# A change to a kernel

A Trainium2 kernel in raw Bass. Each change is traced through the code before it is run; then its result is given, and at the end why.

## The inputs

The reference program's inputs, by name, type and shape:

~~~text
L0_attn_a_x: float32 [8, 256, 128]
L0_attn_a_Wr: float32 [128, 128]
L0_attn_a_Wk: float32 [128, 128]
L0_attn_a_Wv: float32 [128, 128]
L0_attn_a_Wo: float32 [128, 128]
L0_attn_a_decay: float32 [128]
L0_attn_a_ln_w: float32 [128]
L0_attn_b_rotation_params: float32 [16, 8]
L0_attn_b_entangle_params: float32 [16, 8]
L0_ffn_gate_w: float32 [128, 8]
L0_ffn_gate_b: float32 [8]
L0_ffn_w1: float32 [8, 128, 256]
L0_ffn_b1: float32 [8, 256]
L0_ffn_w2: float32 [8, 256, 128]
L0_ffn_b2: float32 [8, 128]
L1_attn_a_time_decay: float32 [16, 1]
L1_attn_a_time_first: float32 [16, 1]
L1_attn_a_time_mix: float32 [1, 1, 128]
L1_attn_a_Wk: float32 [128, 128]
L1_attn_a_Wv: float32 [128, 128]
L1_attn_a_Wr: float32 [128, 128]
L1_attn_a_Wo: float32 [128, 128]
L1_attn_b_A_log: float32 [128, 16]
L1_attn_b_W_xdt: float32 [64, 128]
L1_attn_b_b_xdt: float32 [64]
L1_attn_b_W_dt: float32 [128, 64]
L1_attn_b_b_dt: float32 [128]
L1_attn_b_W_B: float32 [16, 128]
L1_attn_b_b_B: float32 [16]
L1_attn_b_W_C: float32 [16, 128]
L1_attn_b_b_C: float32 [16]
L1_attn_b_D: float32 [128]
L1_ffn_gamma: float32 [128]
L1_ffn_beta: float32 [128]
L1_ffn_w_q: float32 [2048, 128]
L1_ffn_keys: float32 [8, 32, 2, 128]
L1_ffn_key_in: float32 [1024, 128]
L1_ffn_key_out: float32 [1024, 128]
~~~

## The kernel

This version passes the check below. Parts that the changes do not touch are left out, as marked.

~~~python
import concourse.bass as bass
from concourse import mybir
from contextlib import ExitStack
F32 = mybir.dt.float32
F32R = mybir.dt.float32r
BF16 = mybir.dt.bfloat16
F16 = mybir.dt.float16
U32 = mybir.dt.uint32
ALU = mybir.AluOpType
ACT = mybir.ActivationFunctionType
AX = mybir.AxisListType
B, T, D = 8, 256, 128
N = B * T
NT = N // 128
CW = 512
NC = N // CW
BPC = CW // T
HEADS, HD = 16, 8
E, HID, TOPE = 8, 256, 2
HT = HID // 128
NS, DTR = 16, 64
PH, NK = 8, 32
TOPK = 8
NE = NK * NK
RING = 4
ET = NE // 128
LN_EPS, RMS_EPS, BN_EPS = 1e-5, 1e-6, 1e-5
W_STEP, W_ROWS = 32, 96
SPLITS = 7
(V_ROT, V_ENT, V_MIX, V_BDT, V_D, V_GAMMA, V_BETA, V_BXDT, V_BBC) = range(9)
def chunk(c, w=CW):
# ... lines 32 to 36 left out
class Norm:
# ... lines 38 to 63 left out
    def act(self, e, after=lambda c: None):
# ... lines 65 to 73 left out
        for c in range(NC):
# ... lines 75 to 82 left out
            e.activation(k.rstd[:, c % 2, :], k.logv[:, c % 2, :], ACT.Exp,
# ... lines 84 to 110 left out
    def sb(name, shape, dt=F32):
        return made(nc.sbuf_tensor(f"{name}_{k.stage}", shape, dt))
    def sem(name):
        sems.append(nc.alloc_semaphore(name=f"{name}_{k.stage}"))
        return sems[-1]
    return ctx, sb, sem
def load_the_rest(e, t, k, raw):
# ... lines 118 to 137 left out
    e.dma_start(row(V_BBC, 4 * NS, NS), t["L1_attn_b_b_B"].rearrange("(a n) -> a n", a=1)).then_inc(raw.small_loaded, 16)
    e.dma_start(row(V_BBC, 5 * NS, NS), t["L1_attn_b_b_C"].rearrange("(a n) -> a n", a=1)).then_inc(raw.small_loaded, 16)
# ... lines 140 to 142 left out
    e.dma_start(raw.small[0:NS, 3, :], t["L1_attn_b_W_B"]).then_inc(raw.small_loaded, 16)
    e.dma_start(raw.small[NS:2 * NS, 3, :], t["L1_attn_b_W_C"]).then_inc(raw.small_loaded, 16)
# ... lines 145 to 162 left out
def copy_groups(e, engine, k, groups, which, packed, done):
    for g in which:
# ... lines 165 to 169 left out
        if engine == "scalar":
            e.activation(dst, src, ACT.Copy).then_inc(done, 1)
        else:
            e.tensor_copy(dst, src).then_inc(done, 1)
def setup(nc, k, t, raw):
    ctx, sb, sem = phase(nc, k)
    with ctx:
# ... lines 177 to 181 left out
        with nc.Block() as block:
# ... lines 183 to 198 left out
            def _(e):
                e.memset(k.ident[:, :], 0.0).then_inc(filled, 1)
                e.memset(k.mean[:, :], 1.0 / D).then_inc(filled, 1)
                e.wait_ge(filled, 2)
                e.affine_select(out=k.ident[:, :], in_=k.ident[:, :], compare_op=ALU.not_equal, fill=1.0,
# ... lines 204 to 211 left out
                e.tensor_tensor(k.centre[:, :], k.ident[:, :], k.mean[:, :], ALU.subtract).then_inc(const, 1)
# ... lines 213 to 217 left out
            def _(e):
                e.wait_ge(const, 1)
                for c in range(NC):
                    e.wait_ge(load_x[c], 16)
                    for j in range(4):
                        mm = e.transpose(k.bank[c][:, j * 128:(j + 1) * 128], xin[:, 4 * c + j, :], k.ident[:, :])
# ... lines 224 to 227 left out
def prepare(nc, k, raw):
    ctx, sb, sem = phase(nc, k)
    with ctx:
# ... lines 231 to 238 left out
        with nc.Block() as block:
# ... lines 240 to 246 left out
            def _(e):
                e.wait_ge(raw.keys_loaded, 16 * 4)
                e.wait_ge(raw.w_loaded, 16 * 4)
                for g in range(len(groups)):
# ... lines 251 to 253 left out
                    for j in range(4):
                        mm = e.transpose(k.bank[g][:, j * 128:(j + 1) * 128], sources[g][j], k.ident[:, :])
# ... lines 256 to 264 left out
            def _(e):
                copy_groups(e, "scalar", k, groups, range(1, len(groups), 2), packed, copied_act)
                e.wait_ge(multiplied, 1)
                e.activation(k.M[:, :], k.bank[7][:, :], ACT.Copy).then_inc(copied_act, 1)
# ... lines 269 to 279 left out
def store(nc, k, out):
    ctx, sb, sem = phase(nc, k)
    with ctx:
# ... lines 283 to 285 left out
        with nc.Block() as block:
            @block.tensor
            def _(e):
                for c in range(NC):
                    for j in range(4):
                        mm = e.transpose(k.bank[c][:, j * 128:(j + 1) * 128],
                                         k.xT[:, (4 * c + j) * 128:(4 * c + j + 1) * 128], k.ident[:, :])
# ... lines 293 to 305 left out
def decay_attention(nc, k, t, raw):
    ctx, sb, sem = phase(nc, k)
    with ctx:
        ln = Norm(k, sem, "a0")
        dec = sb("dec", [128, 1])
        keep = sb("keep", [128, CW])
        scale = sb("scale", [128, T])
        first = sb("first", [128, T])
        clipm = sb("clipm", [128, CW])
        ksb, sr, y, ysq = sb("ksb", [128, N]), sb("sr", [128, N]), sb("y", [128, N]), sb("ysq", [128, N])
        kv = sb("kv", [128, 2, CW])
        kvm = sb("kvm", [128, 2, CW])
        state = sb("state", [128, 2, CW])
        rst2, yn = sb("rst2", [128, 2, CW]), sb("yn", [128, 2, CW])
# ... lines 320 to 323 left out
        with nc.Block() as block:
# ... lines 325 to 333 left out
            def _(e):
                ln.pe(e)
                e.wait_ge(raw.w0_loaded, 16 * 6)
                for j in range(4):
                    e.transpose(k.bank[7][:, j * 128:(j + 1) * 128], raw.w0[:, j, :], k.ident[:, :])
                e.transpose(k.bank[6][:, 0:2], raw.vec0[:, :], k.ident[0:2, 0:2]).then_inc(w_turned, 1)
# ... lines 340 to 361 left out
            def _(e):
# ... lines 363 to 365 left out
                for c in range(NC):
                    e.wait_ge(proj, 3 * c + 1)
                    e.activation(ksb[:, chunk(c)], k.bank[5][:, :], ACT.Copy).then_inc(k_ready, 1)
# ... lines 369 to 374 left out
                for c in range(NC):
# ... lines 376 to 381 left out
                    e.activation(rst2[:, c % 2, :], k.logv[:, c % 2, :], ACT.Exp, scale=-0.5).then_inc(rs_ready, 1)
            @block.vector
            def _(e):
# ... lines 385 to 399 left out
                e.tensor_tensor_scan(scale[:, :], keep[:, 0:T], first[:, :], 0.0, ALU.mult, ALU.add).then_inc(prep, 1)
                e.wait_ge(prep, 6)
                for b in range(BPC):
                    e.tensor_scalar(clipm[:, b * T:(b + 1) * T], scale[:, :], 1e10, 1.0, ALU.mult, ALU.min).then_inc(prep, 1)
                    e.memset(keep[:, b * T:b * T + 1], 0.0).then_inc(prep, 1)
# ... lines 405 to 429 left out
def mixture(nc, k):
    ctx, sb, sem = phase(nc, k)
    with ctx:
        ln = Norm(k, sem, "moe")
        top, shifted, ex = sb("top", [128, NT]), sb("shifted", [128, NT, E]), sb("ex", [128, NT, E])
        total, best = sb("total", [128, NT]), sb("best", [128, NT, 8])
# ... lines 436 to 441 left out
        pick = sb("pick", [W_ROWS, E, 128], BF16)
# ... lines 443 to 445 left out
        h = sb("h", [128, E, HT, CW])
        hh, hl = sb("hh", [128, RING, HT, CW], F32R), sb("hl", [128, RING, HT, CW], F32R)
        zeroed, logits, g, ex_ready, split = sem("zeroed"), sem("logits"), sem("gate_step"), sem("ex_ready"), sem("split")
        turned, turned_act, turned_dve = sem("turned"), sem("turned_act"), sem("turned_dve")
        hidden, h_ready, w_mm, hw_ready = sem("hidden"), sem("h_ready"), sem("w_mm"), sem("hw_ready")
# ... lines 451 to 456 left out
        def wait(e, s, v):
            if not (isinstance(v, int) and v <= 0):
                e.wait_ge(s, v)
# ... lines 460 to 466 left out
        with nc.Block() as block:
            @block.gpsimd
            def _(e):
                e.memset(part[:, :, :], 0.0).then_inc(zeroed, 1)
                e.wait_ge(zeroed, 1)
                e.memset(pick[:, :, :], 0.0).then_inc(zeroed, 1)
                for s in range(3):
                    e.wait_ge(zeroed, s + 2)
                    e.affine_select(out=pick[:, :, :], in_=pick[:, :, :], compare_op=ALU.not_equal, fill=1.0,
# ... lines 476 to 479 left out
            def _(e):
# ... lines 481 to 487 left out
                def first(c, x):
                    for s in range(HT):
                        j = x * HT + s
                        wait(e, h_ready, c * JT + (j - 3))
# ... lines 492 to 495 left out
                        product(e, k.bank[j % 4][:, :], w, [a[:, bass.ds(c * CW, CW)] for a in (zh, zl)]).then_inc(hidden, 1)
                def turn(c):
                    wait(e, turned_act, c)
                    wait(e, turned_dve, c)
                    for q in range(4):
                        mm = e.transpose(k.bank[TURN][0:W_ROWS, q * 128:(q + 1) * 128], part[:, 4 * c + q, :], k.ident[:, :])
                    mm.then_inc(turned, 1)
                def spread(c, x):
                    wait(e, hw_ready, (c * E + x - 1) * HT)
                    e.matmul(k.bank[W0 + x % 2][:, :], pick[:, x, :], partT16[:, bass.ds(c * CW, CW)],
                             start=True, stop=True).then_inc(w_mm, 1)
                def second(c, x):
                    if x == 0:
                        wait(e, x_done, c)
                        e.matmul(k.bank[SUM][:, :], k.b2[:, :], partT[:, bass.ds(c * CW, CW)], start=True, stop=False)
                    for s in range(HT):
                        wait(e, hh_ready, c * JT + x * HT + s + 1)
                        wait(e, hl_ready, c * JT + x * HT + s + 1)
                        mm = product(e, k.bank[SUM][:, :], [a[:, x, s, :] for a in (k.w2h, k.w2l)],
                                     [a[:, x % RING, s, :] for a in (hh, hl)], start=False, stop=(x == E - 1 and s == HT - 1))
# ... lines 516 to 518 left out
                for t in range(NT):
                    mm = e.transpose(k.bank[W0][:, t * E:(t + 1) * E], gate[:, t * 128:(t + 1) * 128], k.ident[0:E, 0:E])
# ... lines 521 to 546 left out
            def _(e):
                ln.act(e)
                def relu(c, x):
                    for s in range(HT):
# ... lines 551 to 553 left out
                        e.activation(h[:, x, s, :], k.bank[j % 4][:, :], ACT.Relu,
                                     bias=k.b1[:, j:j + 1]).then_inc(h_ready, 1)
                def round_high(c, x):
                    for s in range(HT):
                        wait(e, hw_ready, c * JT + x * HT + s + 1)
                        wait(e, expert_done, c * E + (x - 3))
                        e.activation(hh[:, x % RING, s, :], h[:, x, s, :], ACT.Copy).then_inc(hh_ready, 1)
                def turned_out(c):
                    e.wait_ge(turned, c + 1)
                    e.activation(partT16[:, chunk(c)], k.bank[TURN][0:W_ROWS, :], ACT.Copy).then_inc(turned_act, 1)
# ... lines 564 to 569 left out
                e.activation(ex[:, :, :], shifted[:, :, :], ACT.Exp).then_inc(ex_ready, 1)
# ... lines 571 to 584 left out
            def _(e):
# ... lines 586 to 599 left out
                e.tensor_reduce(total[:, :], ex[:, :, :], AX.X, ALU.add).then_inc(g, 1)
                e.wait_ge(g, 3)
                e.reciprocal(total[:, :], total[:, :]).then_inc(g, 1)
                e.wait_ge(g, 4)
                e.tensor_tensor(ex[:, :, :], ex[:, :, :], along(total[:, :], E), ALU.mult).then_inc(g, 1)
# ... lines 605 to 637 left out
                def add(c):
                    e.wait_ge(expert_done, (c + 1) * E)
                    e.tensor_tensor(k.xT[:, bass.ds(c * CW, CW)], k.bank[SUM][:, :], k.xT[:, bass.ds(c * CW, CW)],
                                    ALU.add).then_inc(x_done, 1)
                def body(c):
                    for x in range(E):
                        wait(e, w_mm, c * E + x + 1)
                        for s in range(HT):
                            wait(e, h_ready, c * JT + x * HT + s + 1)
                            e.tensor_tensor(h[:, x, s, :], k.bank[W0 + x % 2][:, :], h[:, x, s, :],
                                            ALU.mult).then_inc(hw_ready, 1)
                        for s in range(HT):
                            wait(e, hh_ready, c * JT + x * HT + s + 1)
                            wait(e, expert_done, c * E + (x - 3))
                            e.tensor_tensor(hl[:, x % RING, s, :], h[:, x, s, :], hh[:, x % RING, s, :],
# ... lines 653 to 674 left out
def head_attention(nc, k):
    ctx, sb, sem = phase(nc, k)
    with ctx:
        ln = Norm(k, sem, "hd")
        q = sb("q", [128, 2, CW])
        rest = sb("rest", [128, 2, CW])
        parts = sb("parts", [128, NC, 2, 3, CW], BF16)
        kept = nc.dram_tensor("attention_parts", (2, HEADS, PARTS, HD, N), BF16, kind="Internal").ap()
        slots = sb("slots", [128, SLOTS, 2, HALF, T], BF16)
        V = sb("V", [128, NT, HEADS, HD + 1])
        m = sb("m", [128, 2, HEADS])
        negm, nrest = sb("negm", [HEADS, T]), sb("nrest", [HEADS, T])
        mparts = sb("mparts", [HEADS, 2, MAX_ROWS, T], BF16)
        P = sb("P", [128, 2, 2, 2, T])
        Vh = sb("Vh", [128, 2, 2, HEADS, CB])
        both = sb("both", [128, 2, T])
# ... lines 691 to 704 left out
        def wait(e, s, v):
            if not (isinstance(v, int) and v <= 0):
                e.wait_ge(s, v)
        with nc.Block() as block:
            @block.sync
            def _(e):
                def keep_first():
                    for part, ready in enumerate((hi_ready, mid_ready, lo_ready)):
                        e.wait_ge(ready, 2)
                        for w in range(2):
                            e.dma_start(kept[w, :, part if w == 0 else PARTS - 1 - part, :, chunk(0)],
                                        parts[:, 0, w, part, :]).then_inc(parts_kept[0], 16)
                def load(b):
                    u = b % SLOTS
                    for a in range(2):
                        for w in range(2):
                            for to, part, n in RUNS_OF_PARTS[w]:
                                e.dma_start(slots[64 * a + to * HD:64 * a + (to + n) * HD, u, w, :, :],
                                            kept[w, HALF * a:HALF * (a + 1), part:part + n, :, b * T:(b + 1) * T]
# ... lines 724 to 751 left out
            def _(e):
# ... lines 753 to 756 left out
                for c in range(NC):
                    for w in range(2):
                        n = 2 * c + w
                        e.wait_ge(mid_ready, n + 1)
                        e.tensor_tensor(parts[:, c, w, 2, :], rest[:, n % 2, :], parts[:, c, w, 1, :],
# ... lines 762 to 775 left out
            def _(e):
                def high(n):
# ... lines 778 to 780 left out
                    e.activation(parts[:, c, w, 0, :], src, ACT.Copy).then_inc(hi_ready, 1)
                def mid(n):
                    e.wait_ge(rest_ready, n + 1)
                    e.activation(parts[:, n // 2, n % 2, 1, :], rest[:, n % 2, :], ACT.Copy).then_inc(mid_ready, 1)
                def values_out(c):
                    e.wait_ge(v_turned, c + 1)
                    e.activation(V[:, 4 * c:4 * c + 4, :, 0:HD].rearrange("p t h d -> p (t h) d"),
                                 k.bank[4 + c % 2].rearrange("p (a d) -> p a d", d=HD), ACT.Copy).then_inc(v_ready, 1)
                def keep(c):
                    e.wait_ge(lo_ready, 2 * (c + 1))
                    for w in range(2):
                        for part in range(PARTS):
                            e.dma_start(kept[w, :, part if w == 0 else PARTS - 1 - part, :, chunk(c)],
                                        parts[:, c, w, part, :]).then_inc(parts_kept[c], 16)
# ... lines 795 to 812 left out
                def both_out(b):
                    e.wait_ge(pv_group, (b + 1) * G2)
                    wait(e, both_turned, b)
                    e.activation(both[:, :, :], k.bank[6].rearrange("p (r t) -> p r t", r=2),
                                 ACT.Copy).then_inc(both_ready, 1)
                def step(b, u):
                    for g in range(G2):
# ... lines 820 to 823 left out
                        e.activation(P[:, g % 2, :, :, :].rearrange("p a j t -> p (a j t)"),
                                     k.psum[:, 2 + 2 * (g % 2):4 + 2 * (g % 2), :].rearrange("p a n -> p (a n)"),
                                     ACT.Exp).then_inc(p_ready, 1)
# ... lines 827 to 829 left out
            def _(e):
                ln.pe(e)
                for c in range(NC):
# ... lines 833 to 835 left out
                    for j in range(4):
                        mm = e.transpose(k.bank[4 + c % 2][:, j * 128:(j + 1) * 128],
                                         k.zT[:, (4 * c + j) * 128:(4 * c + j + 1) * 128], k.ident[:, :])
                    mm.then_inc(v_turned, 1)
                e.wait_ge(v_ready, NC)
                def scores_for_max(b, n):
# ... lines 842 to 845 left out
                    for x in range(2):
                        mm = e.matmul(k.bank[a][:, x * T:(x + 1) * T],
# ... lines 848 to 850 left out
                def turn_max(b):
                    wait(e, max_ready, (b + 1) * G1)
                    wait(e, x_done, b - AHEAD)
                    for s in range(2):
                        mm = e.transpose(k.bank[7][0:HEADS, s * 128:(s + 1) * 128], m[:, s, :], k.ident[:, :])
                    mm.then_inc(mt_ready, 1)
                def scores(b, g):
# ... lines 858 to 861 left out
                    for j in range(2):
                        for a in range(2):
                            rows = slice(64 * a, 64 * a + QK_ROWS + MAX_ROWS)
                            mm = e.matmul(k.psum[:, 2 + 2 * (g % 2) + a, j * T:(j + 1) * T],
# ... lines 866 to 868 left out
                def values(b, u, g):
# ... lines 870 to 873 left out
                    for j in range(2):
                        for a in range(2):
                            h = head(g, a)
                            c = h // 2
                            mm = e.matmul(k.bank[6][c * CB:(c + 1) * CB, a * T:(a + 1) * T], Vh[:, u, j, HALF * a + h, :],
                                          P[:, g % 2, a, j, :], start=(g % 4 == 0 and j == 0), stop=(g % 4 == 3 and j == 1))
                    mm.then_inc(pv_group, 1)
                def turn_both(b):
# ... lines 882 to 884 left out
                    for i in range(2):
                        for r in range(2):
                            mm = e.transpose(k.bank[7][:, (2 * i + r) * 128:(2 * i + r + 1) * 128],
                                             both[:, r, i * 128:(i + 1) * 128], k.ident[:, :])
                    mm.then_inc(both_turned, 1)
                def turn_out(b):
                    wait(e, o_ready, b + 1)
                    for i in range(2):
                        mm = e.transpose(k.bank[7][:, i * 128:(i + 1) * 128], o[:, i, :], k.ident[:, :])
# ... lines 894 to 923 left out
            def _(e):
# ... lines 925 to 930 left out
                def rests(c):
                    for w in range(2):
# ... lines 933 to 938 left out
                        e.tensor_tensor(rest[:, n % 2, :], src, parts[:, c, w, 0, :], ALU.subtract).then_inc(rest_ready, 1)
# ... lines 940 to 950 left out
                def maxima(b, u, between):
# ... lines 952 to 962 left out
                    e.tensor_scalar(negm[:, :], k.bank[7][0:HEADS, 0:T], -1.0, None, ALU.mult).then_inc(mstep, 1)
# ... lines 964 to 983 left out
                def add(b):
                    e.wait_ge(o_turned, b + 1)
                    e.tensor_tensor(k.xT[:, bass.ds(b * T, T)], k.bank[7][:, 0:T], k.xT[:, bass.ds(b * T, T)],
# ... lines 987 to 1003 left out
def time_mix_attention(nc, k):
    ctx, sb, sem = phase(nc, k)
    with ctx:
        ln = Norm(k, sem, "a1")
        mixed, xm = sb("mixed", [128, 2, CW]), sb("xm", [128, 2, CW])
        w = sb("w", [128, 1])
        now = sb("now", [128, 1])
        keep = sb("keep", [128, CW])
        kc, gate_r = sb("kc", [128, 2, CW]), sb("gate_r", [128, 2, CW])
        ek, kv = sb("ek", [128, 2, CW]), sb("kv", [128, 2, CW])
        en, floor = sb("en", [128, 2, CW]), sb("floor", [128, 1])
        past_k, past_kv = sb("past_k", [128, 2, CW]), sb("past_kv", [128, 2, CW])
        num, den = sb("num", [128, 2, CW]), sb("den", [128, 2, CW])
# ... lines 1017 to 1020 left out
        def batches(a):
            return a.rearrange("p (b t) -> p b t", t=T)
        gated, floor_set, mixed_ready, en_ready, den_ready = sem("gated"), sem("floor_set"), sem("mixed_ready"), sem("en_ready"), sem("den_ready")
        with nc.Block() as block:
            @block.gpsimd
            def _(e):
                e.memset(floor[:, :], 1e-16).then_inc(floor_set, 1)
                for c in range(NC):
# ... lines 1029 to 1034 left out
                    e.tensor_tensor(o[:, :, 1:T], a[:, :, 1:T], p[:, :, 0:T - 1], ALU.add).then_inc(den_ready, 1)
# ... lines 1036 to 1058 left out
            def _(e):
                ln.act(e)
                e.activation(w[:, :], k.smallT[:, 3, 64:65], ACT.Exp).then_inc(w1_ready, 1)
                e.activation(now[:, :], k.smallT[:, 3, 32:33], ACT.Exp).then_inc(w1_ready, 1)
                e.wait_ge(w1_ready, 2)
                e.activation(w[:, :], w[:, :], ACT.Exp, scale=-1.0).then_inc(w_ready, 1)
                e.wait_ge(floor_set, 1)
                def mixed_in(c):
# ... lines 1067 to 1069 left out
                    e.activation(mixed[:, c % 2, :], k.zT[:, chunk(c)], ACT.Copy, scale=k.vec(V_MIX)).then_inc(mixed_ready, 1)
                def weights(c):
# ... lines 1072 to 1076 left out
                    e.activation(ek[:, c % 2, :], kc[:, c % 2, :], ACT.Exp).then_inc(ek_ready, 1)
# ... lines 1078 to 1097 left out
            def _(e):
# ... lines 1099 to 1104 left out
                for b in range(BPC):
                    e.memset(keep[:, b * T:b * T + 1], 0.0).then_inc(prep, 1)
                e.wait_ge(prep, 2 + BPC)
                def mix(c):
# ... lines 1109 to 1113 left out
                    e.scalar_tensor_tensor(out=o[:, :, 1:T], in0=z[:, :, 0:T - 1], scalar=k.one_minus_mix[:, 0:1],
                                           in1=a[:, :, 1:T], op0=ALU.mult, op1=ALU.add).then_inc(mix_ready, 1)
# ... lines 1116 to 1121 left out
                for c in range(NC):
# ... lines 1123 to 1142 left out
                    e.scalar_tensor_tensor(out=o[:, :, 1:T], in0=a[:, :, 1:T], scalar=now[:, 0:1],
                                           in1=p[:, :, 0:T - 1], op0=ALU.mult, op1=ALU.add).then_inc(step, 1)
# ... lines 1145 to 1150 left out
def state_space(nc, k):
    ctx, sb, sem = phase(nc, k)
    with ctx:
        ln = Norm(k, sem, "ss")
        one = sb("one", [128, 1])
        xdt = sb("xdt", [DTR, CW])
        v, neg = sb("v", [128, CW]), sb("neg", [128, CW])
        dt, dtu = sb("dt", [128, 2, CW]), sb("dtu", [128, 2, CW])
        bc, bc_rest, bc_mid = sb("bc", [6 * NS, CW]), sb("bc_rest", [6 * NS, CW]), sb("bc_mid", [6 * NS, CW], BF16)
        HIGH, MID, LOWEST = slice(4 * NS, 6 * NS), slice(2 * NS, 4 * NS), slice(0, 2 * NS)
        parts = sb("parts", [6 * NS, 2, CW], BF16)
# ... lines 1162 to 1185 stand in the diff
                e.memset(one[:, :], 1.0).then_inc(set_up, 1)
                e.memset(one_of[:, :], 0.0).then_inc(picked, 1)
                for s in range(3):
                    e.wait_ge(picked, s + 1)
                    e.affine_select(out=one_of[:, :], in_=one_of[:, :], compare_op=ALU.not_equal, fill=1.0,
                                    base=-2 * NS * s, pattern=[[-1, 2 * NS]], channel_multiplier=1).then_inc(picked, 1)
                e.wait_ge(picked, 4)
                def lowest(c):
# ... lines 1194 to 1199 stand in the diff
                    for n in range(NS):
                        g = c * NS + n
                        if n == 13 and c + 1 < NC:
                            e.wait_ge(bu_ready, g)
                            lowest(c + 1)
                            e.wait_ge(parts_ready, c + 2)
                        e.wait_ge(bs_ready, g + 1)
# ... lines 1207 to 1212 stand in the diff
                def rows_x(c):
                    if c >= 2:
                        e.wait_ge(x_done, c - 1)
                    e.matmul(rows_bank(c)[0:DTR, :], k.w_xdtT, k.zT[:, chunk(c)], start=True, stop=True).then_inc(xdt_mm, 1)
                def rows_bc(c):
                    e.matmul(rows_bank(c)[HIGH, :], k.w_bcT, k.zT[:, chunk(c)], start=True, stop=True).then_inc(bc_mm, 1)
                def steps(c):
# ... lines 1220 to 1225 left out
                rows_bc(0)
                e.wait_ge(ln.z_ready, 2)
                steps(0)
                e.wait_ge(pick_ready, 1)
                e.wait_ge(ln.z_ready, NC)
                def spread_b(g):
                    c, n = g // NS, g % NS
# ... lines 1233 to 1248 stand in the diff
                    c, n = g // NS, g % NS
                    if g + 3 < UNITS:
# ... lines 1251 to 1259 stand in the diff
                            rows_bc(c + 1)
                        if n == 7:
                            steps(c + 1)
            @block.scalar
            def _(e):
                ln.act(e)
                e.activation(k.A[:, :], k.A[:, :], ACT.Exp).then_inc(A_step, 1)
# ... lines 1267 to 1275 left out
                def high_in(c):
                    e.wait_ge(bc_ready, c + 1)
                    wait(e, c_mm, (c - 1) * NS)
                    e.activation(parts[HIGH, c % 2, :], bc[HIGH, :], ACT.Copy).then_inc(hi_ready, 1)
                def mid_in(c):
                    e.wait_ge(rest_ready, c + 1)
                    wait(e, parts_ready, c)
                    wait(e, mid_moved, c)
                    e.activation(bc_mid[HIGH, :], bc_rest[HIGH, :], ACT.Copy).then_inc(mid_ready, 1)
                def exponential(c):
                    e.wait_ge(neg_ready, c + 1)
                    e.activation(neg[:, :], neg[:, :], ACT.Exp).then_inc(ex_ready, 1)
                def logarithm(c):
                    e.wait_ge(ex_ready, c + 1)
                    e.activation(neg[:, :], neg[:, :], ACT.Ln, bias=one[:, 0:1]).then_inc(log_ready, 1)
# ... lines 1291 to 1302 stand in the diff
                high_in(0)
                mid_in(0)
                exponential(0)
                logarithm(0)
# ... lines 1307 to 1312 stand in the diff
                        if n == 6:
                            x_in(c + 1)
                        if n == 7:
                            bc_in(c + 1)
                        if n == 8:
                            high_in(c + 1)
                        if n == 11:
                            mid_in(c + 1)
                        if n == 12:
# ... lines 1322 to 1330 stand in the diff
                e.tensor_copy(pick[:, :, :], along(one_of[:, :], 128)).then_inc(pick_ready, 1)
                def rest(c):
                    e.wait_ge(hi_ready, c + 1)
                    wait(e, parts_ready, c)
                    e.tensor_tensor(bc_rest[HIGH, :], bc[HIGH, :], parts[HIGH, c % 2, :], ALU.subtract).then_inc(rest_ready, 1)
                def steps_in(c):
                    e.wait_ge(dt_mm, c + 1)
                    wait(e, dt_ready, c)
# ... lines 1339 to 1342 left out
                def middle(c):
                    e.wait_ge(mid_ready, c + 1)
                    wait(e, c_mm, (c - 1) * NS)
                    e.tensor_copy(parts[MID, c % 2, :], bc_mid[HIGH, :]).then_inc(mid_moved, 1)
                def steps_out(c):
                    e.wait_ge(log_ready, c + 1)
                    wait(e, ab_ready, (c - 1) * NS)
                    wait(e, bu_ready, (c - 1) * NS)
# ... lines 1351 to 1358 left out
                def add(c):
                    e.wait_ge(zd_ready, c + 1)
                    e.wait_ge(y_mm, (c + 1) * NS)
                    e.tensor_tensor(k.xT[:, chunk(c)], k.bank[Y_BANK + c % 2][:, :], k.zT[:, chunk(c)], ALU.add).then_inc(x_done, 1)
                ln.dve(e)
                e.wait_ge(A_step, 1)
                e.tensor_scalar(k.A[:, :], k.A[:, :], -1.0, None, ALU.mult).then_inc(A_step, 1)
                e.wait_ge(ln.z_ready, NC)
                rest(0)
# ... lines 1368 to 1374 stand in the diff
                for g in range(UNITS):
                    c, n = g // NS, g % NS
                    if c and n == 2:
                        add(c - 1)
                    if c + 1 < NC:
                        if n == 9:
                            rest(c + 1)
                        if n == 10:
                            steps_in(c + 1)
                        if n == 12:
                            middle(c + 1)
                        if n == 14:
                            steps_out(c + 1)
                    if n == 14:
# ... lines 1389 to 1401 stand in the diff
PK = PH * TOPK
FOLDS = 5
PICKS = (((1, 4), 15), ((4, TOPK), 20))
PICK_LEFT = 10
OW = 64
QW = 32
QUARTERS = 4
RUNS = (((0, 1), (0, 8)), ((1, 2), (0, 4)), ((2, 4), (0, 2)), ((4, 8), (0, 1)))
# ... lines 1410 to 1414 left out
def product_keys(nc, k):
    ctx, sb, sem = phase(nc, k)
    with ctx:
# ... lines 1418 to 1430 left out
        total, share = sb("total", [128, 2 * PH]), sb("share", [128, 2 * PH, 8])
# ... lines 1432 to 1452 left out
        def wait(e, s, v):
            if v > 0:
                e.wait_ge(s, v)
# ... lines 1456 to 1467 left out
        with nc.Block() as block:
            @block.tensor
            def _(e):
# ... lines 1471 to 1487 left out
                def turn(p):
# ... lines 1489 to 1493 left out
                    for i, src in enumerate((split[:, 0, :], split[:, 1, :], share[:, :, :].rearrange("p a b -> p (a b)"))):
                        mm = e.transpose(k.bank[TB][:, i * 128:(i + 1) * 128], src, k.ident[:, :])
                    mm.then_inc(turned, 1)
                def outer(p, a):
                    wait(e, oh_ready, 2 * p + a + 1)
                    wait(e, pairs_ready, 4 * p + 2 * a + 2)
                    for q in range(2):
                        done = QUARTERS * p + 2 * a + q
                        wait(e, w_out, done - 1)
                        for i in range(16):
                            for h in range(2):
                                n = q * QW + h * 16 + i
                                mm = e.matmul(k.psum[h * LOW:(h + 1) * LOW, O0 + 2 * q + i // 8, i % 8 * 4 * HI:(i % 8 + 1) * 4 * HI],
# ... lines 1507 to 1509 left out
                def join(p, a):
                    for q in range(2):
                        wait(e, low_out, QUARTERS * p + 2 * a + q + 1)
                        for b in range(2):
                            mm = e.matmul(k.psum[:, O0 + 2 * q + b, :].rearrange("p (m j s) -> p s m j", s=2, j=HI)[:, HIGHER], ident16[:, :],
                                          low_part_of[:, q, b, :, :], start=False, stop=True, skip_group_check=True)
                        mm.then_inc(joined, 1)
                def out(p):
                    if not last(p):
                        wait(e, low_share, p + 2)
                    for r in range(2):
                        e.matmul(k.bank[TB if r == 0 else XB][:, 384:512], k.ident[:, :],
# ... lines 1522 to 1548 left out
            def _(e):
# ... lines 1550 to 1554 left out
                e.activation(bn_scale[:, :], bn_log[:, :], ACT.Exp, scale=-0.5).then_inc(bn_rstd, 1)
# ... lines 1556 to 1560 left out
                def new_x(p):
                    wait(e, out_mm, p + 1)
                    for r, b in enumerate((TB, XB)):
                        i = e.activation(tokens_of(k.xT, p, r),
                                         k.bank[b][:, 384:512].rearrange("p (q r i) -> p q r i", q=QUARTERS, r=2), ACT.Copy)
                    i.then_inc(x_done, 1)
                def sims_out(p):
                    wait(e, topi_ready, p)
                    for t in range(2):
                        wait(e, a_mm, sim_use(p) + t + 1)
                        e.activation(sims[:, t, :], k.bank[A0 + t][:, :], ACT.Copy).then_inc(a_used, 1)
# ... lines 1572 to 1577 left out
                def numbers(p):
                    wait(e, topi_ready, p + 1)
                    wait(e, cand_key_ready, p)
                    e.activation(topf[:, 0, :, :], topi[:, 0, :, :], ACT.Copy, scale=float(NK)).then_inc(topf_ready, 1)
                    e.activation(topf[:, 1, :, :], topi[:, 1, :, :], ACT.Copy).then_inc(topf_ready, 1)
                def positions(p):
                    wait(e, pos_ready, p + 1)
                    wait(e, hit_ready, len(PICKS) * p)
                    e.activation(posf[:, :, :].rearrange("p b a -> p a b"), pos[:, :, :], ACT.Copy).then_inc(posf_ready, 1)
                def exponentials(p):
                    wait(e, shifted_ready, p + 1)
                    wait(e, share_ready, p)
                    e.activation(ex[:, :, :], shifted[:, :, :], ACT.Exp).then_inc(ex_ready, 1)
                    e.preload_act_table(ACT.Gelu)
                def split_out(p):
                    wait(e, split_i_ready, p + 1)
                    wait(e, turned, p)
                    e.activation(split[:, :, :], split_i[:, :, :], ACT.Copy).then_inc(split_ready, 1)
                def turned_parts_out(p):
# ... lines 1597 to 1599 left out
                    e.activation(part_of_share(HIGHER), k.bank[TB][:, 256:384], ACT.Copy, scale=UP).then_inc(turned_out_part, 1)
                    e.activation(highT[:, :], k.bank[TB][:, 128:256], ACT.Copy).then_inc(turned_out_part, 1)
                    e.activation(lowT[:, :], k.bank[TB][:, 0:128], ACT.Copy).then_inc(turned_out, 1)
                def spread(p, a, r):
# ... lines 1604 to 1606 left out
                    e.activation(paired[half, r, :, :].bitcast(F32)[:, :, a * OW:(a + 1) * OW], rows[half, :, a * OW:(a + 1) * OW],
                                 ACT.Copy).then_inc(pairs_ready, 1)
                def low_out_of(p, a, q):
# ... lines 1610 to 1612 left out
                    e.activation(low_part_of[:, q, :, :, :],
                                 k.psum[:, O0 + 2 * q:O0 + 2 * q + 2, :].rearrange("p b (m j s) -> p s b m j", s=2, j=HI)[:, LOWER],
                                 ACT.Copy).then_inc(low_out, 1)
                def weights_out(p, a, q):
# ... lines 1617 to 1619 left out
                    e.activation(WG[:, :, a * OW + q * QW:a * OW + (q + 1) * QW].rearrange("p j (r n) -> p j r n", r=2),
                                 k.psum[:, O0 + 2 * q:O0 + 2 * q + 2, :].rearrange("p b (n r j s) -> p s j r (b n)", r=2, s=2, j=HI)[:, HIGHER],
                                 ACT.Copy, scale=1.0 / UP).then_inc(w_out, 1)
# ... lines 1623 to 1626 left out
                e.activation(low_no[:, :, :], along(k.iota_f[:, 0:LOW], OW), ACT.Copy).then_inc(low_made, 1)
# ... lines 1628 to 1671 left out
            def _(e):
# ... lines 1673 to 1680 left out
                e.tensor_copy(ident16[:, :], k.ident[:, :]).then_inc(ident_made, 1)
# ... lines 1682 to 1721 left out
            def _(e):
# ... lines 1723 to 1776 left out
                def pick(p):
# ... lines 1778 to 1798 left out
                def experts(p):
# ... lines 1800 to 1809 left out
                    e.tensor_reduce(total[:, :], ex[:, :, :], AX.X, ALU.add).then_inc(total_ready, 1)
                    wait(e, total_ready, 2 * p + 1)
                    e.reciprocal(total[:, :], total[:, :]).then_inc(total_ready, 1)
                    wait(e, total_ready, 2 * p + 2)
                    wait(e, turned, p)
                    e.tensor_tensor(share[:, :, :], ex[:, :, :], along(total[:, :], 8), ALU.mult).then_inc(share_ready, 1)
# ... lines 1816 to 1839 left out
                pick(0)
# ... lines 1841 to 1843 left out
                for p in range(PAIRS):
# ... lines 1845 to 1857 left out
                    if not last(p):
                        pick(p + 1)
# ... lines 1860 to 1864 left out
def build(nc, t, out, stages):
    ctx = ExitStack()
    with ctx:
        def sb(name, shape, dt=F32):
            return ctx.enter_context(nc.sbuf_tensor(name, shape, dt))
        k = Kit()
        k.psum = ctx.enter_context(nc.psum_tensor("psum", [128, 8, CW], F32))
        k.bank = [k.psum[:, i, :] for i in range(8)]
        k.xT, k.zT = sb("xT", [128, N]), sb("zT", [128, N])
        k.ident, k.mean, k.centre = sb("ident", [128, 128]), sb("mean", [128, 128]), sb("centre", [128, 128])
# ... lines 1875 to 1883 left out
        k.A, k.qscale, k.one_minus_mix = sb("A", [128, NS]), sb("qscale", [128, 1]), sb("one_minus_mix", [128, 1])
        k.sq, k.logv, k.rstd = sb("sq", [128, 2, CW]), sb("logv", [128, 2, CW]), sb("rstd", [128, 2, CW])
        k.vec = lambda v: k.smallT[:, 0, v:v + 1]
        k.b1 = k.smallT[:, 0, 32:32 + E * HT]
        k.w_xdtT, k.w_dtT, k.w_bcT = k.smallT[:, 1, 0:DTR], k.smallT[0:DTR, 2, :], k.smallT[:, 3, 0:2 * NS]
# ... lines 1889 to 1910 left out
def kernel(**inputs):
# ... lines 1912 to 1921 left out
    out = nc.dram_tensor("out_0_dram", (B, T, D), _mybir.dt.float32, kind="ExternalOutput").ap()
# ... lines 1923 to 1925 left out
~~~

## The check

Each version is built for the chip and then run in the instruction-level simulator with its race detector on. The run must end, and the outputs must be finite and agree with the reference within bounds. A version can fail by a data race, a semaphore race, a deadlock, NaN or inf, wrong values, a read of memory that it has not written, or a refusal by the build. The simulator fills memory that was never written with NaN and refuses most reads of bytes that still belong to an earlier tile. The race detector takes semaphore waits and drains, with what follows from them, as order. Queue order serves between TensorE's matmuls and transposes, except in the row-tile case below; on another engine it does not order a compute instruction's write after an earlier compute instruction's read, whatever the distance. It also counts as data races, when nothing orders them, two engines on one PSUM bank and 32-partition quadrant, reads included; two matmuls from different row tiles of one tiling mode into one bank and quadrant; and two Pool instructions in which different Q7 cores both read or both write the same 16 partitions, the cores being counted from each operand's start partition. A wait on an engine's compute instruction covers its earlier compute instructions. Most reads of SBUF or PSUM bytes last written under another tensor's name are refused, padding included.

## Change 1, to the kernel above

~~~diff
--- before.py
+++ after.py
@@ -1162,24 +1162,32 @@
         one_of = sb("one_of", [6 * NS, 2 * NS])
         pick = sb("pick", [6 * NS, 2 * NS, 128], BF16)
         Bs, Bu = sb("Bs", [128, RING, CW]), sb("Bu", [128, RING, CW])
-        h, hc = sb("h", [128, 2, CW]), sb("hc", [128, RING, CW])
+        h, hc, Cs = sb("h", [128, RING, CW]), sb("hc", [128, RING, CW]), sb("Cs", [128, CW])
+        hc_pool_ready, cs_ready = sem("hc_pool_ready"), sem("cs_ready")
         set_up, picked, A_step, pick_ready, restart = sem("set_up"), sem("picked"), sem("A_step"), sem("pick_ready"), sem("restart")
         xdt_mm, xdt_ready, dt_mm, bc_mm, v_ready, neg_ready = sem("xdt_mm"), sem("xdt_ready"), sem("dt_mm"), sem("bc_mm"), sem("v_ready"), sem("neg_ready")
         ex_ready, log_ready, dt_ready, dtu_ready = sem("ex_ready"), sem("log_ready"), sem("dt_ready"), sem("dtu_ready")
         bc_ready, hi_ready, rest_ready, mid_ready, mid_moved, parts_ready = sem("bc_ready"), sem("hi_ready"), sem("rest_ready"), sem("mid_ready"), sem("mid_moved"), sem("parts_ready")
         b_mm, c_mm, bs_ready, ab_ready, bu_ready = sem("b_mm"), sem("c_mm"), sem("bs_ready"), sem("ab_ready"), sem("bu_ready")
         h_ready, hc_ready, y_mm, zd_ready, x_done = sem("h_ready"), sem("hc_ready"), sem("y_mm"), sem("zd_ready"), sem("x_done")
-        B_BANK, C_BANK, A_BANK, Y_BANK = 0, 2, 4, 6
+        B_BANK, C_BANK, A_BANK, Y_BANK = 0, 1, 3, 6
+        FACTORS = 3
         UNITS = NC * NS
         def wait(e, s, v):
             if v > 0:
                 e.wait_ge(s, v)
         def after_first(a):
             return a.rearrange("p (b t) -> p b t", t=T)[:, :, 1:T]
+        def on_pool(g):
+            return g >= 0 and g % 4 == 1
+        def by_pool(g):
+            return (g + 3) // 4
+        def by_dve(g):
+            return g + 1 - by_pool(g)
         def rows_bank(c):
-            return k.bank[A_BANK if c == 0 else Y_BANK + c % 2]
+            return k.bank[Y_BANK + c % 2]
         def steps_bank(c):
-            return k.bank[A_BANK + 1 if c == 0 else Y_BANK + c % 2]
+            return k.bank[Y_BANK + (1 if c == 0 else c % 2)]
         with nc.Block() as block:
             @block.gpsimd
             def _(e):
@@ -1194,6 +1202,12 @@
                     e.wait_ge(mid_ready, c + 1)
                     wait(e, c_mm, (c - 1) * NS)
                     e.tensor_tensor(parts[LOWEST, c % 2, :], bc_rest[HIGH, :], bc_mid[HIGH, :], ALU.subtract).then_inc(parts_ready, 1)
+                def read_out(g):
+                    e.wait_ge(cs_ready, by_pool(g))
+                    e.wait_ge(h_ready, g + 1)
+                    if g >= RING:
+                        e.wait_ge(y_mm, g - RING + 2)
+                    e.tensor_tensor(hc[:, g % RING, :], Cs[:, :], h[:, g % RING, :], ALU.mult).then_inc(hc_pool_ready, 1)
                 lowest(0)
                 e.wait_ge(parts_ready, 1)
                 for c in range(NC):
@@ -1207,6 +1221,8 @@
                         e.wait_ge(dtu_ready, c + 1)
                         wait(e, h_ready, g - RING + 1)
                         e.tensor_tensor(Bu[:, g % RING, :], Bs[:, g % RING, :], dtu[:, c % 2, :], ALU.mult).then_inc(bu_ready, 1)
+                        if on_pool(g - 2):
+                            read_out(g - 2)
             @block.tensor
             def _(e):
                 ln.pe(e)
@@ -1233,16 +1249,22 @@
                     if n == 0:
                         e.wait_ge(parts_ready, c + 1)
                         e.wait_ge(mid_moved, c + 1)
-                    wait(e, bs_ready, g - 1)
-                    e.matmul(k.bank[B_BANK + g % 2][:, :], pick[:, n, :], parts[:, c % 2, :], start=True, stop=True).then_inc(b_mm, 1)
+                    wait(e, bs_ready, g)
+                    e.matmul(k.bank[B_BANK][:, :], pick[:, n, :], parts[:, c % 2, :], start=True, stop=True).then_inc(b_mm, 1)
                 def spread_c(g):
                     c, n = g // NS, g % NS
-                    wait(e, hc_ready, g - 1)
+                    if on_pool(g - 2):
+                        e.wait_ge(cs_ready, by_pool(g - 2))
+                    elif g >= 2:
+                        e.wait_ge(hc_ready, by_dve(g - 2))
                     e.matmul(k.bank[C_BANK + g % 2][:, :], pick[:, n + NS, :], parts[:, c % 2, :], start=True, stop=True).then_inc(c_mm, 1)
+                def total(g):
+                    e.matmul(k.bank[Y_BANK + g // NS % 2][:, :], k.ident[:, :], hc[:, g % RING, :], start=(g % NS == 0),
+                             stop=(g % NS == NS - 1)).then_inc(y_mm, 1)
                 spread_b(0)
                 spread_c(0)
+                spread_c(1)
                 spread_b(1)
-                spread_c(1)
                 spread_b(2)
                 e.wait_ge(v_ready, 1)
                 for g in range(UNITS):
@@ -1251,9 +1273,12 @@
                         spread_b(g + 3)
                     if g + 2 < UNITS:
                         spread_c(g + 2)
-                    e.wait_ge(hc_ready, g + 1)
-                    e.matmul(k.bank[Y_BANK + c % 2][:, :], k.ident[:, :], hc[:, g % RING, :], start=(n == 0),
-                             stop=(n == NS - 1)).then_inc(y_mm, 1)
+                    if not on_pool(g):
+                        e.wait_ge(hc_ready, by_dve(g))
+                        total(g)
+                    if on_pool(g - 1):
+                        e.wait_ge(hc_pool_ready, by_pool(g - 1))
+                        total(g - 1)
                     if c + 1 < NC:
                         if n == 3:
                             rows_x(c + 1)
@@ -1291,12 +1316,16 @@
                 def b_in(g):
                     e.wait_ge(b_mm, g + 1)
                     wait(e, bu_ready, g - RING + 1)
-                    e.activation(Bs[:, g % RING, :], k.bank[B_BANK + g % 2][:, :], ACT.Copy).then_inc(bs_ready, 1)
+                    e.activation(Bs[:, g % RING, :], k.bank[B_BANK][:, :], ACT.Copy).then_inc(bs_ready, 1)
+                def c_in(g):
+                    e.wait_ge(c_mm, g + 1)
+                    wait(e, hc_pool_ready, by_pool(g) - 1)
+                    e.activation(Cs[:, :], k.bank[C_BANK + g % 2][:, :], ACT.Copy).then_inc(cs_ready, 1)
                 def factor(g):
                     c, n = g // NS, g % NS
                     e.wait_ge(dt_ready, c + 1)
-                    wait(e, h_ready, g - 1)
-                    e.activation(after_first(k.bank[A_BANK + g % 2][:, :]), after_first(dt[:, c % 2, :]), ACT.Exp,
+                    wait(e, h_ready, g - FACTORS + 1)
+                    e.activation(after_first(k.bank[A_BANK + g % FACTORS][:, :]), after_first(dt[:, c % 2, :]), ACT.Exp,
                                  scale=k.A[:, n:n + 1]).then_inc(ab_ready, 1)
                 x_in(0)
                 bc_in(0)
@@ -1307,6 +1336,7 @@
                 e.wait_ge(A_step, 2)
                 e.wait_ge(restart, 1)
                 b_in(0)
+                b_in(1)
                 for g in range(UNITS):
                     c, n = g // NS, g % NS
                     if c + 1 < NC:
@@ -1322,9 +1352,11 @@
                             exponential(c + 1)
                         if n == 13:
                             logarithm(c + 1)
-                    if g + 1 < UNITS:
-                        b_in(g + 1)
+                    if g + 2 < UNITS:
+                        b_in(g + 2)
                     factor(g)
+                    if on_pool(g - 1):
+                        c_in(g - 1)
             @block.vector
             def _(e):
                 e.wait_ge(picked, 4)
@@ -1368,7 +1400,7 @@
                 steps_in(0)
                 e.wait_ge(v_ready, 1)
                 e.wait_ge(xdt_ready, 1)
-                e.memset(k.psum[:, A_BANK:A_BANK + 2, :].rearrange("p a (b t) -> p (a b) t", t=T)[:, :, 0:1], 0.0).then_inc(restart, 1)
+                e.memset(k.psum[:, A_BANK:A_BANK + FACTORS, :].rearrange("p a (b t) -> p (a b) t", t=T)[:, :, 0:1], 0.0).then_inc(restart, 1)
                 middle(0)
                 steps_out(0)
                 e.wait_ge(restart, 1)
@@ -1389,13 +1421,17 @@
                         skip(c)
                     e.wait_ge(ab_ready, g + 1)
                     e.wait_ge(bu_ready, g + 1)
-                    wait(e, hc_ready, g - 1)
-                    e.tensor_tensor_scan(h[:, g % 2, :], k.bank[A_BANK + g % 2][:, :], Bu[:, g % RING, :], 0.0,
+                    if on_pool(g) and g >= RING:
+                        e.wait_ge(hc_pool_ready, by_pool(g - RING))
+                    elif g >= RING:
+                        e.wait_ge(hc_ready, by_dve(g - RING))
+                    e.tensor_tensor_scan(h[:, g % RING, :], k.bank[A_BANK + g % FACTORS][:, :], Bu[:, g % RING, :], 0.0,
                                          ALU.mult, ALU.add).then_inc(h_ready, 1)
-                    e.wait_ge(h_ready, g + 1)
-                    e.wait_ge(c_mm, g + 1)
-                    wait(e, y_mm, g - RING + 1)
-                    e.tensor_tensor(hc[:, g % RING, :], k.bank[C_BANK + g % 2][:, :], h[:, g % 2, :], ALU.mult).then_inc(hc_ready, 1)
+                    if not on_pool(g):
+                        e.wait_ge(h_ready, g + 1)
+                        e.wait_ge(c_mm, g + 1)
+                        wait(e, y_mm, g - RING + 1)
+                        e.tensor_tensor(hc[:, g % RING, :], k.bank[C_BANK + g % 2][:, :], h[:, g % RING, :], ALU.mult).then_inc(hc_ready, 1)
                 add(NC - 1)
 PAIRS = NT // 2
 PW = 256
~~~

### Trace

1. Hunks in order.
 - Declarations: `h` grows from two slots to RING=4. `Cs` [128, CW] and the semaphores `hc_pool_ready` and `cs_ready` are new. Banks become B=0, C=1..2, A=3..5, Y=6..7. `on_pool`, `by_pool` and `by_dve` are added. `rows_bank` and `steps_bank` for c=0 move to banks 6 and 7.
 - Pool: `read_out(g)` is defined, and called as `read_out(g - 2)` after `Bu`.
 - PE: `spread_b` uses one bank with `wait(e, bs_ready, g)`. `spread_c` waits on `cs_ready` or `hc_ready`. The prologue order changes. `total` is split out, with pool units added one trip later.
 - ACT: `b_in` runs one unit further ahead, `c_in` is new, and `factor` uses three banks.
 - DVE: the memset covers three banks. The scan writes `h[g % RING]` with new waits, and `hc` is skipped for pool units.

2. Helper counts. UNITS=64, and pool units are 1, 5, ..., 61. `by_pool(1)=1`, `by_pool(4)=1`, `by_pool(5)=2`, `by_pool(61)=16`. `by_dve(0)=1`, `by_dve(2)=2`, `by_dve(3)=3`, `by_dve(4)=4`. These equal the numbers of units of each kind up to g. `on_pool` rejects negative g. The last `read_out` is at g=63 for unit 61, so all 16 run.

3. Is the `y_mm` count still right now that totals run out of order? PE issues 0, 2, 1, 3, 4, 6, 5, 7, 8. Hence `y_mm` is 3 after total 1, 4 after total 3 and 7 after total 5. `read_out(5)` overwrites hc slot 1 and waits `g - RING + 2` = 3, which is total 1. DVE `hc(6)` waits 3, and total 2 was number 2. `hc(7)` waits 4, total 3. `hc(8)` waits 5, total 4. Slot 1 is written only by Pool and the other slots only by DVE. Each chunk starts with n=0 (`start`) and ends 14, 13, 15, so `stop` lands on the last one, and `y_mm >= (c + 1) * NS` in `add` covers all sixteen.

4. Slots of `h`. Scan 5 overwrites slot 1, read by `read_out(1)`, and waits `hc_pool_ready` 1. Scan 6 overwrites slot 2 and waits `hc_ready` 2, which is hc(0) and hc(2). Scan 4 waits 1. The scan is on the same engine as the earlier reader, but these waits supply the order that the queue does not. `read_out` waits `h_ready` g+1 before reading.

5. `Cs`. ACT writes it in `c_in(1)` after `c_mm` 2. `read_out(1)` waits `cs_ready` 1. `c_in(5)` waits `hc_pool_ready` 1 before overwriting. The first read follows a full write of the same tensor. Pool's operands are all SBUF, as the Trainium skill's PSUM page demands (GpSimd cannot access PSUM); this is the purpose of the copy. All three operands start at partition 0, so each Q7 core stays on its own rows.

6. Bank conflicts on B and C. `spread_b(g)` into bank 0 waits `bs_ready` g, so `b_in(g-1)` has finished reading. `spread_c(3)` overwrites bank 2 after `c_in(1)` through `cs_ready` 1. `spread_c(4)` waits `hc_ready` 2, hc(2). `spread_c(5)` waits `hc_ready` 3, hc(3). `c_in(5)` waits `c_mm` 6. ACT reading bank 2 for unit 1 and DVE reading bank 1 for unit 2 are different banks.

7. A banks. `factor(g)` waits `h_ready` g-2, the scan of g-3, the last reader of bank 3+g%3. `factor(3)` waits 1. Column 0 of each batch stays zero: the memset now spans banks 3..5, and `factor` writes columns 1:T only, after `restart`. The memset follows `ln.z_ready` NC, so any norm use of bank 3 that feeds z is over.

8. Could the first rows and steps in banks 6 and 7 meet readers left from the norm? The Norm body is left out. In `decay_attention`, however, `ln.pe(e)` is followed only by `e.wait_ge(raw.w0_loaded, 16 * 6)` and then by full-width transposes into banks 7 and 6. In that passing kernel, no unordered norm read can remain on those banks after `ln.pe`, and the same Norm class is used here.

9. Does bank 6 or 7 get overwritten too soon? `total(0)` writes bank 6, read earlier by `x_in(0)` and `bc_in(0)`. It waits `hc_ready` 1. DVE waited `xdt_ready` before that, and `ab_ready` 1 covers ACT's earlier `bc_in(0)`. `rows_x(1)` at g=3 overwrites bank 7 after `v_ready` and `hc_ready`, by which `steps_in(0)` on DVE is done. `rows_x(0)` and `rows_bc(0)` write partitions 0:64 and 64:96, which are different quadrants. `rows_x(2)` still waits `x_done` 1.

10. Deadlock, prologue. PE issues b0, c0, c1, then b1 after `b_in(0)` and b2 after `b_in(1)`. ACT's `b_in(0)` waits `restart`, whose DVE chain needs only `v_ready` and `xdt_ready`. b0 waits `mid_moved` 1, from `middle(0)` on DVE. No cycle.

11. Deadlock, first trips. PE g=1: b4 needs `b_in(3)` (ACT g=1), then c3 needs `cs_ready` 1. ACT g=2: `b_in(4)` needs b4, already issued ahead of c3, and `bu_ready` 1; then `factor(2)` and `c_in(1)`. Pool g=3: Bu3, then `read_out(1)`. PE g=2: total 2, then total 1 on `hc_pool_ready` 1. At PE g=5, b8 precedes c7. ACT g=6 takes `b_in(8)`, `factor(6)` on `h_ready` 4 and `c_in(5)`, freeing c7. The pattern repeats.

12. Deadlock, chunk edge. Pool at n=13 stops for `mid_ready`, which ACT gives at n=11. ACT there needs `rest` from DVE n=9, and DVE holds `factor` 8 by then. b16 (PE g=13) needs `middle` from DVE n=12 and Pool's `lowest`, neither of which needs b16. PE g=14 waits for `read_out(13)`: Pool g=15 needs Bu15 and `c_in(13)`, and ACT g=14 needs b16, issued at PE g=13. `steps_out` at DVE n=14 needs ACT n=13. The exact trip of `rows_bc` is unseen, before n=7; ACT's `bc_in` at n=7 is free of it provided PE passes g=6, which needs `c_in(5)` at ACT g=6 and so completes.

13. Reuse of `parts`. `high_in(c)` waits only `c_mm` (c-1)*16, and must also cover the last `spread_b` of chunk c-2. In the loop `spread_b(g + 3)` is issued before `spread_c(g + 2)`, and matmuls complete in program order, so the count covers it. The prologue reorder affects units 0 to 2 only. `Bs` slots keep `bu_ready` g-3, and `Bu` slots keep `h_ready` g-3.

14. Space: `h` adds 4 KiB and `Cs` 2 KiB per partition. The total cannot be formed, but `mixture` alone holds about 64 KiB in `h`, `hh` and `hl`, about as much as this phase's printed buffers. Two more semaphores are small growth.

15. Weighing: no fault was found. The riskiest access is Pool's write of hc slot 1 against the out-of-order totals, closed by `e.wait_ge(y_mm, g - RING + 2)`. Next comes the move of the first rows to banks 6 and 7, argued from another phase. The version should pass.

Verdict before the run: it passes the check (chance of passing: 89 in 100).

### Result

The version passed the check. It also gave the right result on a Trainium2 chip.

## Why change 1 passed

A near version failed with a data race:

~~~text
PsumBankConflict: PSUM bank conflict (core 0): DVE READ(psum) and the earlier PE WRITE(psum) both use PSUM bank 3, partitions 0-31, and nothing orders them: the earlier instruction is PE instruction #3566 and engine DVE is only synchronized with PE instructions through #3565.
Prior Instruction I-10708 :  PE Matmult wait:S[ss_z_ready_8]>=1 out=[dt.float32@psum_set+1536:[[4096, 64], [1, 512]]] in=[dt.float32@zT_set:[[2048, 128], [1, 512]], dt.float32@smallT_set+128:[[512, 128], [1, 64]]] start_tensor_calc=True stop_tensor_calc=True tile_size=(128, 64) tile_position=(0, 0)  update:S[xdt_mm_8]++1
[cut]
~~~

From that version to this one:

~~~diff
--- before.py
+++ after.py
@@ -1186,7 +1186,7 @@
             return g + 1 - by_pool(g)
         def rows_bank(c):
-            return k.bank[A_BANK if c == 0 else Y_BANK + c % 2]
+            return k.bank[Y_BANK + c % 2]
         def steps_bank(c):
-            return k.bank[A_BANK + 1 if c == 0 else Y_BANK + c % 2]
+            return k.bank[Y_BANK + (1 if c == 0 else c % 2)]
         with nc.Block() as block:
             @block.gpsimd
~~~

The easiest break was the first projection of chunk 0. `A_BANK` falls from 4 to 3, so the old `k.bank[A_BANK if c == 0 else Y_BANK + c % 2]` would put it in bank 3; in the passing kernel the same expression meant bank 4.

The near version did that. The message prints `psum_set+1536`, which is 3 × 512 columns, hence bank 3, with 64 partitions and `xdt_mm_8`: the matmul of `rows_x(0)`. It waited only for `ss_z_ready_8` at 1. A DVE read of bank 3 was synchronized with PE only through #3565, one before that matmul, #3566. The DVE instruction is not named; it is likely a Norm read for a later chunk, and the Norm body is left out.

The check's rule decides: two engines on one PSUM bank and quadrant need an order, reads included. The Trainium skill's PSUM page states the same hazard on the chip.

The changed line returns `k.bank[Y_BANK + c % 2]`, so these rows go to bank 6, and the first steps go to bank 7. Bank 3 is then first touched in the printed lines by the `restart` memset, after DVE's `e.wait_ge(ln.z_ready, NC)`. Elsewhere, `e.wait_ge(y_mm, g - RING + 2)` keeps Pool's `hc` slot safe although totals run 0, 2, 1, 3.

The trace in hindsight. Step 8 decided the place where the near version broke. It inferred that banks 6 and 7 are free after `ln.pe` from `decay_attention`, because the Norm body is left out; the pass settles that doubt for the simulator, and the separate chip run gave the right result. It did not observe that leaving the rows at `A_BANK` would put them in bank 3.

Step 8 has one false detail: "full-width transposes into banks 7 and 6". Only bank 7 gets all 512 columns; bank 6 gets `[:, 0:2]`, two columns on all partitions. The bank inference survives, since the rule goes by bank and quadrant.

The counts in steps 3 to 6 recount correctly. Step 4's "on the same engine as the earlier reader" holds only for slots 0, 2 and 3 of `h`; the reader of slot 1 is Pool's `read_out`. Step 10's "needs only `v_ready` and `xdt_ready`" is too narrow: before the memset DVE also waits in `rest(0)` on `hi_ready` and in `steps_in(0)` on `dt_mm`, but ACT's `high_in(0)` and PE's `steps(0)` come before `b_in(0)` and `spread_b(0)`, so no cycle arises. Step 12 is wrong that the trip of `rows_bc` is unseen: by the hunk's line numbers `rows_bc(c + 1)` is the line right after `rows_x(c + 1)`, at the same indent under `if n == 3:`. That is before n=7, as the step needs, and the pass shows no deadlock there.

To carry over. When a PSUM bank constant is renumbered, recompute every expression built on it, including a one-time first use, and check that the engines which used the newly reached bank before are ordered before its first write.
